# A change to a kernel

A Trainium2 kernel in raw Bass. Each change is traced through the code before it is run; then its result is given, and at the end why.

## The inputs

From the reference program:

~~~python
kernel_name = 'mk_xattn_ffn_d1_seqx_r4_293de5'
~~~

The reference program's inputs, by name, type and shape:

~~~text
x: float32 [2, 512, 512]
ctx_2048: float32 [2, 1024, 512]
L0_xattn_Wq: float32 [512, 512]
L0_xattn_bq: float32 [512]
L0_xattn_Wkv: float32 [512, 1024]
L0_xattn_bkv: float32 [1024]
L0_xattn_Wp: float32 [512, 512]
L0_xattn_bp: float32 [512]
L0_ffn_Wg: float32 [8, 512, 512]
L0_ffn_Wu: float32 [8, 512, 512]
L0_ffn_Wd: float32 [8, 512, 512]
L0_ffn_Wr: float32 [512, 8]
L0_ffn_temperature: float32 [1]
~~~

## The kernel

This version passes the check below. Parts that the changes do not touch are left out, as marked.

~~~python
import concourse.bass as bass
from concourse import mybir
from contextlib import ExitStack
import numpy as np
F32, F16, BF16 = mybir.dt.float32, mybir.dt.float16, mybir.dt.bfloat16
I16, I32 = mybir.dt.int16, mybir.dt.int32
ALU = mybir.AluOpType
ACT = mybir.ActivationFunctionType
AX = mybir.AxisListType
P = 128
T, S, D = 1024, 2048, 512
H, HD = 16, 32
HQ = 8
E, F = 8, 512
HALF = T // 2
DK = D // P
QT, KT = T // P, S // P
SG = S // 512
WS = 64.0
PS = 2.0 ** 14
SUBNORMAL = 2.0 ** 24
Q_BANKS = (4, 5, 7, 3)
LN255 = float(np.log(255.0))
HALVES = (slice(0, 2), slice(2, 4))
PASSES = ((0, 0), (0, 1), (1, 0))
LN_EPS = 1e-5
RSQRT_GUESS = 0x5F3759DF
GOLDEN_CENTER = float(1.0 / np.e)
GOLDEN_LOWER = float(0.5 - np.log(4.0 / 3.0))
GOLDEN_UPPER = 0.5
class Steps:
    def __init__(self, engine, sem, base=0, passed=None):
        self.engine, self.sem, self.base, self.n, self.passed = engine, sem, base, 0, passed
    def mark(self, instruction):
        self.n += 1
        instruction.then_inc(self.sem, 1)
        return self.n
    def after(self, n):
        self.engine.wait_ge(self.sem, self.base + n)
    def link(self, instruction):
        self.mark(instruction)
        self.engine.wait_ge(self.sem, self.base + self.n)
        if self.passed:
            self.passed()
def before(k, n):
    return max(k - n, 0) if isinstance(k, int) else k - n
def xattn_moe(nc, A_x, A_ctx, A_wq, A_bq, A_wkv, A_bkv, A_wp, A_bp, A_wg, A_wu, A_wd, A_wr, A_temp, out):
# ... lines 48 to 51 left out
    x1_rows = nc.dram_tensor("x1_rows", (T, 2 * D), F16, kind="Internal").ap()
    w_rows = [w.rearrange("e (c p) n -> e p c n", p=P) for w in (A_wg, A_wu, A_wd)]
    ctx = ExitStack()
    with ctx:
        def sb(name, shape, dt=F32):
            return ctx.enter_context(nc.sbuf_tensor(name, shape, dt))
        def sem(name):
            return ctx.enter_context(nc.semaphore(name))
# ... lines 60 to 62 left out
        spare = sb("spare", [P, 12288])
        work = sb("work", [P, 13824])
        resid = sb("resid", [P, QT, D])
        values_region = sb("values_region", [P, KT * D // 2])
        def view(region, at, words, dt, pattern=None, **dims):
            v = region[:, at:at + words]
            if dt != F32:
                v = v.bitcast(dt)
            return v.rearrange(pattern, **dims) if pattern else v
        key_parts = view(keys_region, 0, H * S // 4, F16, "p (h k) -> p h k", h=H // 2)
        q_int = view(query_region, 0, H * T // 4, F16, "p (h q) -> p h q", h=H // 2)
        v_int = view(values_region, 0, KT * D // 2, F16, "p (t d) -> p t d", t=KT)
        tok_T = view(token_region, 0, DK * T, F16, "p (k t) -> p k t", k=2 * DK)
        wkv_raw = view(token_region, 0, DK * 2 * D, F32, "p (c n) -> p c n", c=DK)
        wkv_hl = view(query_region, 0, DK * 2 * D, F16, "p (l c n) -> p l c n", l=2, c=DK)
        v_T = view(spare, 0, DK * S, F32, "p (m k) -> p m k", m=DK)
        wq_hl = view(spare, 8192, 2048, F16, "p (l c n) -> p l c n", l=2, c=DK)
        wp_raw = view(spare, 10240, 2048, F32, "p (c n) -> p c n", c=DK)
        ctx_T = view(work, 0, 8192, F16, "p (g s k t) -> p g s k t", g=SG, s=DK, k=2 * DK)
        ctx_raw = view(work, 8192, 2048, F32, "p (s d) -> p s d", s=DK)
        wq_raw = view(work, 8192, 2048, F32, "p (c n) -> p c n", c=DK)
        ctx_hl = view(work, 10240, 2048, F16, "p (s l d) -> p s l d", s=DK, l=2)
        bias_raw = view(work, 12288, 1024, F32, "p (n d) -> p n d", n=2)
        bias_hi = view(work, 13312, 512, F16, "p (n d) -> p n d", n=2)
        k_cut = [view(values_region, 512 * n, 512, F16, "p (h r d) -> p h r d", h=H, r=2) for n in range(2)]
        k_deq = [view(values_region, 1024 + 512 * n, 512, F32, "p (h d) -> p h d", h=H) for n in range(2)]
        k_int = [view(values_region, 2048 + 256 * n, 256, I16, "p (h d) -> p h d", h=H) for n in range(2)]
        x_norm = view(values_region, 2560, 512, F32)
        x_hl = view(values_region, 3072, 512, F16, "p (l d) -> p l d", l=2)
        bp_all = view(values_region, 3584, 512, F32)
        q_cut = [view(work, 12288 + 512 * n, 512, F16, "p (h r d) -> p h r d", h=H, r=2) for n in range(2)]
        q_i16 = [view(work, 13312 + 256 * n, 256, I16, "p (h d) -> p h d", h=H) for n in range(2)]
        v_i16 = view(work, 0, DK * S // 2, I16, "p (m k) -> p m k", m=DK)
        v_T_int = view(work, 4096, DK * S // 2, F16, "p (m k) -> p m k", m=DK)
        p_int = [view(work, 1024 * n, 1024, I16) for n in range(4)]
        p_bits = [view(work, 1024 * n, 1024, F16) for n in range(4)]
        staged = [view(spare, 6144 + 2048 * n, 2048, F32) for n in range(2)]
        p_T = [view(work, 4096 + 1024 * n, 1024, F16, "p (t q) -> p t q", t=KT) for n in range(4)]
        att = view(work, 8192, 512, F32)
        att_hl = view(work, 8704, 512, F16, "p (l d) -> p l d", l=2)
        att_T = view(work, 9216, 512, F16, "p (k t) -> p k t", k=2 * DK)
        q_now = view(work, 9728, 512, F16, "p (h q) -> p h q", h=H // 2)
        wp_hl = view(work, 10240, 2048, F16, "p (l c n) -> p l c n", l=2, c=DK)
        x1 = view(work, 12288, 512, F32)
        x1_norm = view(work, 12800, 512, F32)
        x1_hl = view(work, 13312, 512, F16, "p (l d) -> p l d", l=2)
        g_gt, g_eq = (view(work, 10240 + 512 * n, 512, F32, "p (t a b) -> p t a b", t=QT, a=E) for n in range(2))
        tok_w = view(work, 11264, QT * E * 5 // 2, BF16, "p (t e c) -> p t e c", t=QT, e=E)
        slot = view(work, 11424, QT * E, F32, "p (t e) -> p t e", t=QT)
        masks = view(work, 11488, (QT + 1) * E // 2, BF16)
        mask = masks[:, 0:QT * E].rearrange("p (t e) -> p t e", t=QT)
        w_raw = [view(spare, 2048 * m, 2048, F32, "p (c n) -> p c n", c=DK) for m in range(3)]
        w_hl = [[view(region, at + 2048 * m, 2048, F16, "p (l c n) -> p l c n", l=2, c=DK) for m in range(3)]
                for region, at in ((spare, 6144), (keys_region, 0))]
        y_out = view(keys_region, 6144, 2048, F32, "p (s d) -> p s d", s=DK)
        hid_T = [view(query_region, 2048 * c, 2048, F16, "p (l f t) -> p l f t", l=2, f=DK) for c in range(2)]
        x_sel_T = [view(work, 2048 * c, 2048, F16, "p (s k t) -> p s k t", s=DK, k=2 * DK) for c in range(2)]
        x_sel = [view(work, 4096 + 2048 * c, 2048, F16, "p (s n) -> p s n", s=DK) for c in range(2)]
        select = view(work, 8192, 2048, BF16, "p (t s) -> p t s", t=QT)
        e_work = resid[:, :, :].rearrange("p t d -> p (t d)")
        tanh_g = [view(e_work, 512 * n, 512, F32) for n in range(2)]
        gate_1 = [view(e_work, 1024 + 512 * n, 512, F32) for n in range(2)]
        hidden = [view(e_work, 2048 + 512 * n, 512, F32) for n in range(2)]
        scratch = sb("scratch", [P, P])
        bias_hl = sb("bias_hl", [P, 2, D], F16)
        bias_one = sb("bias_one", [P, P], F16)
        bv_col = sb("bv_col", [P, DK])
        wr_raw = sb("wr_raw", [P, DK, E])
        wr_hl = sb("wr_hl", [P, 2, DK, E], F16)
        temp = sb("temp", [P, 1])
        r_temp = sb("r_temp", [P, 1])
        k_amax, k_step, k_rstep = (sb(n, [P, H]) for n in ("k_amax", "k_step", "k_rstep"))
        v_part = sb("v_part", [P, DK, SG])
        v_amax, v_step, v_rstep, v_fold = (sb(n, [P, DK]) for n in ("v_amax", "v_step", "v_rstep", "v_fold"))
        ln_stats = sb("ln_stats", [P, QT, 6])
        ln_mv = sb("ln_mv", [P, QT, 2])
        ln_a, ln_b = (sb(n, [P, QT]) for n in ("ln_a", "ln_b"))
        ln_rstd = sb("ln_rstd", [P, QT])
        ln_mean = sb("ln_mean", [P, QT])
        q_amax, q_rstep = (sb(n, [P, H]) for n in ("q_amax", "q_rstep"))
        q_quantum = scratch[:, :].rearrange("p (t h) -> p t h", t=QT)
        q_step = sb("q_step", [P, QT, H])
# ... lines 145 to 148 left out
        p_sum = sb("p_sum", [P, H])
        p_rsum = sb("p_rsum", [P, HQ])
        ln1_stats = sb("ln1_stats", [P, 2, 6])
        ln1_mv = sb("ln1_mv", [P, 2])
# ... lines 153 to 160 left out
        earlier = sb("earlier", [P, P], BF16)
        slot_row = sb("slot_row", [P, HALF], F16)
        token = sb("token", [P, 3, QT], I32)
        slot_now = sb("slot_now", [P, QT])
# ... lines 165 to 167 left out
        psum = ctx.enter_context(nc.psum_tensor("psum", [P, 8, 512], F32))
        def bank(b):
            return psum[:, b, :]
# ... lines 171 to 173 left out
        dve_step, act_step, pool_step = sem("dve_step"), sem("act_step"), sem("pool_step")
# ... lines 175 to 182 left out
            sem(n) for n in ("v_full", "v_max_done", "v_scaled", "v_rounded", "v_halved", "vT_in"))
        v_out = [sem(f"v_out{b}") for b in range(2)]
        ln_summed, ln_ready, x_norm_ready, x_hi, x_cut, xT_in, x_biased = (
            sem(n) for n in ("ln_summed", "ln_ready", "x_norm_ready", "x_hi", "x_cut", "xT_in", "x_biased"))
        wq_hi, wq_ready, wp_hi, wp_ready = (
            sem(n) for n in ("wq_hi", "wq_ready", "wp_hi", "wp_ready"))
        q_full = sem("q_full")
        q_out, q_cut_ready, qT_in = ([sem(f"{n}{b}") for b in range(2)] for n in ("q_out", "q_cut_ready", "qT_in"))
        scores_full, scores_taken, bias_made, exp_done = (
            sem(n) for n in ("scores_full", "scores_taken", "bias_made", "exp_done"))
        pv_done = sem("pv_done")
        probsT_in = [sem(f"probsT_in{b}") for b in range(4)]
        att_ready, att_cut, attT_in = (sem(n) for n in ("att_ready", "att_cut", "attT_in"))
        proj_full, proj_out, x1_added, x1T_in = (sem(n) for n in ("proj_full", "proj_out", "x1_added", "x1T_in"))
        att_hi, x1_normed, x1_hi, x1_cut = sem("att_hi"), sem("x1_normed"), sem("x1_hi"), sem("x1_cut")
        q_now_ready, x1_stats, pool_passed = (sem(n) for n in ("q_now_ready", "x1_stats", "pool_passed"))
        deviation_ready = sem("deviation_ready")
        logits_full = sem("logits_full")
        neg_exp, dist_ready, dist_exp = sem("neg_exp"), sem("dist_ready"), sem("dist_exp")
        tri_ready = sem("tri_ready")
        mask_ready, count_full, n_ready = sem("mask_ready"), sem("count_full"), sem("n_ready")
        w_in = [sem(f"w_in{m}") for m in range(3)]
        w_hi = [sem(f"w_hi{m}") for m in range(3)]
        w_ready = [sem(f"w_ready{m}") for m in range(3)]
        select_ready, list_full, slots_ready = sem("select_ready"), sem("list_full"), sem("slots_ready")
        gathered = [[sem(f"gathered{c}{t}") for t in range(DK)] for c in range(2)]
        selT_in = [sem(f"selT_in{c}") for c in range(2)]
        gate_full, up_full, tanh_ready = sem("gate_full"), sem("up_full"), sem("tanh_ready")
        hidden_ready = [sem(f"hidden_ready{b}") for b in range(2)]
        hid_hi, hid_cut, down_full = sem("hid_hi"), sem("hid_cut"), sem("down_full")
        y_ready = [sem(f"y_ready{b}") for b in range(2)]
# ... lines 214 to 218 left out
        def _(sp):
            def passed():
                sp.sem_inc(sp_passed, 1)
            def load_ctx(g):
                sp.dma_start(ctx_raw, ctx_g[bass.ds(g, 1)].rearrange("a p s d -> (a p) s d")).then_inc(ctx_in, 16)
# ... lines 224 to 231 left out
            def transpose_ctx(g):
                for t in range(DK):
                    if t in (0, DK // 2):
                        sp.wait_ge(ctx_cut, 2 * g + t // 2 + 1)
                        passed()
                    sp.dma_start_transpose(ctx_T[:, bass.ds(g, 1), t].rearrange("p a k t -> p (a k) t"),
                                           ctx_hl[:, t].rearrange("p l d -> p (l d)")).then_inc(ctxT_in[t], 16)
            def transpose_keys(i, b):
                sp.wait_ge(k_cut_ready[b], i + 1)
                passed()
                sp.dma_start_transpose(key_parts[:, :, bass.ds(i * 2 * P + b * P, P)], k_cut[b].rearrange("p h r d -> p (h r d)")
                                       ).then_inc(kT_in[b], 16)
            def transpose_x(j):
                sp.wait_ge(x_cut, j + 1)
                passed()
                sp.dma_start_transpose(tok_T[:, :, bass.ds(j * P, P)], x_hl.rearrange("p l d -> p (l d)")).then_inc(xT_in, 16)
            def key_pair(i):
                transpose_keys(i, 0)
                transpose_keys(i, 1)
                transpose_x(i)
# ... lines 252 to 287 left out
            def load_weights(k, e, matrices=range(3)):
                for m in matrices:
                    sp.wait_ge(w_ready[m], k)
                    passed()
                    src = w_rows[m][bass.ds(e, 1)].rearrange("a p c n -> (a p) c n")
                    sp.dma_start(w_raw[m], src).then_inc(w_in[m], 16)
            def transpose_attention(j):
                sp.wait_ge(att_cut, j + 1)
                passed()
                sp.dma_start_transpose(att_T, att_hl.rearrange("p l d -> p (l d)")).then_inc(attT_in, 16)
            def store_rows(j):
                sp.wait_ge(x1_cut, j + 1)
                passed()
                rows = x1_hl.rearrange("p l d -> p (l d)")
                sp.dma_start_transpose(tok_T[:, :, bass.ds(j * P, P)], rows).then_inc(x1T_in, 16)
                sp.dma_start(x1_rows[bass.ds(j * P, P), :], rows).then_inc(rows_stored, 16)
                sp.dma_start(out_rows[bass.ds(j * P, P), :], x1).then_inc(stored, 16)
            def transpose_tile(i, first, after_rows):
                for h in range(H):
                    u = H * i + h
# ... lines 308 to 327 left out
            def transpose_selected(i, par):
                for t in range(DK):
                    sp.wait_ge(gathered[par][t], 16 * i + 16)
                    if t == 0:
                        sp.wait_ge(up_full, DK * before(2 * i + par, 1))
                    passed()
                    sp.dma_start_transpose(x_sel_T[par][:, t], x_sel[par][:, t, :]).then_inc(selT_in[par], 16)
            def experts(k0):
                i0 = k0 // 2
                if k0:
                    load_weights(k0, 0)
                load_weights(k0 + 1, 1)
                transpose_selected(i0, 0)
                with sp.Fori(0, E // 2 - 1) as i:
                    transpose_selected(i + i0, 1)
                    load_weights(2 * i + 2 + k0, 2 * i + 2)
                    transpose_selected(i + 1 + i0, 0)
                    load_weights(2 * i + 3 + k0, 2 * i + 3)
                transpose_selected(E // 2 - 1 + i0, 1)
# ... lines 347 to 353 left out
        def _(pool):
            def passed():
                pool.sem_inc(pool_passed, 1)
            own = Steps(pool, pool_step)
            nc.gpsimd.memset(ln255[:, :], LN255).then_inc(const_ready, 1)
            own.mark(nc.gpsimd.memset(bias_one[:, :], 0.0))
            own.link(nc.gpsimd.memset(bias_hl[:, :, :], 0.0))
            for row in (0, 32):
                own.link(nc.gpsimd.memset(bias_one[row:row + 1, :], 1.0))
# ... lines 363 to 377 left out
            def rsqrt_steps(own, var, y, t):
                own.link(nc.gpsimd.tensor_scalar(var, var, LN_EPS, None, ALU.add))
                own.link(nc.gpsimd.tensor_scalar(y.bitcast(I32), var.bitcast(I32), -0.5, float(RSQRT_GUESS), ALU.mult, ALU.add))
                for _ in range(3):
                    own.link(nc.gpsimd.tensor_tensor(t, y, y, ALU.mult))
                    own.link(nc.gpsimd.tensor_tensor(t, t, var, ALU.mult))
                    own.link(nc.gpsimd.tensor_scalar(t, t, -0.5, 1.5, ALU.mult, ALU.add))
                    own.link(nc.gpsimd.tensor_tensor(y, y, t, ALU.mult))
            def row(j):
                return resid[:, bass.ds(j, 1), :].rearrange("p a d -> p (a d)")
            def keys_low(j):
                for b in range(2):
                    pool.wait_ge(k_hi, 2 * j + b + 1)
                    nc.gpsimd.tensor_tensor(k_cut[b][:, :, 1, :], k_deq[b], k_cut[b][:, :, 0, :], ALU.subtract
                                            ).then_inc(k_cut_ready[b], 1)
            def x_low(j):
                pool.wait_ge(x_hi, j + 1)
                nc.gpsimd.tensor_tensor(x_hl[:, 1, :], x_norm, x_hl[:, 0, :], ALU.subtract).then_inc(x_cut, 1)
                nc.gpsimd.tensor_tensor(row(j), row(j), bp_all, ALU.add).then_inc(x_biased, 1)
            keys_low(0)
            pool.wait_ge(ln_summed, 1)
            own.mark(nc.gpsimd.tensor_copy(ln_mean[:, :], ln_mv[:, :, 0]))
            own.link(nc.gpsimd.tensor_copy(ln_a[:, :], ln_mv[:, :, 1]))
            rsqrt_steps(own, ln_a[:, :], ln_rstd[:, :], ln_b[:, :])
            pool.sem_inc(ln_ready, 1)
            pool.wait_ge(small_in, 64)
            x_low(0)
            with pool.Fori(1, QT) as j:
                keys_low(j)
                x_low(j)
            def queries_now(i, second):
                pairs = slice(DK * second, DK * second + DK)
                nc.gpsimd.tensor_copy(q_now[:, pairs, :], q_int[:, pairs, bass.ds(i * P, P)]).then_inc(q_now_ready, 1)
            norm_steps = 15
            def attention_lo(j):
                pool.wait_ge(att_hi, j + 1)
                nc.gpsimd.tensor_tensor(att_hl[:, 1, :], att, att_hl[:, 0, :], ALU.subtract).then_inc(att_cut, 1)
            def add_rows(j):
                for half in range(2):
                    columns = slice(256 * half, 256 * half + 256)
                    pool.wait_ge(proj_out, 2 * j + half + 1)
                    passed()
                    nc.gpsimd.tensor_tensor(x1[:, columns], x1[:, columns], row(j)[:, columns], ALU.add).then_inc(x1_added, 1)
            def deviation(j):
                add_rows(j)
                pool.wait_ge(x1_stats, j + 1)
                passed()
                own = Steps(pool, pool_step, norm_base + norm_steps * j, passed)
                own.link(nc.gpsimd.tensor_copy(ln1_var[:, :], ln1_mv[:, 1:2]))
                rsqrt_steps(own, ln1_var[:, :], ln1_y[:, :], ln1_t[:, :])
                assert own.n == norm_steps
            def normalise(j):
                deviation(j)
                nc.gpsimd.tensor_scalar(x1_norm, x1, ln1_mv[:, 0:1], ln1_y[:, :], ALU.subtract, ALU.mult).then_inc(x1_normed, 1)
                pool.wait_ge(x1_hi, j + 1)
                nc.gpsimd.tensor_tensor(x1_hl[:, 1, :], x1_norm, x1_hl[:, 0, :], ALU.subtract).then_inc(x1_cut, 1)
            def next_queries(i, second):
                pool.wait_ge(scores_full, 2 * H * (i - 1) + H * (1 + second))
                passed()
                queries_now(i, second)
            pool.wait_ge(wq_ready, 1)
            pool.wait_ge(qT_in[0], 16)
            queries_now(0, 0)
            queries_now(0, 1)
            own.base, own.n = own.base + own.n, 0
            pool.wait_ge(wp_hi, DK)
            for c in range(DK):
                own.link(nc.gpsimd.tensor_scalar(wp_raw[:, c, :], wp_raw[:, c, :], v_fold[:, c:c + 1], None, ALU.mult))
                nc.gpsimd.tensor_tensor(wp_hl[:, 1, c, :], wp_raw[:, c, :], wp_hl[:, 0, c, :], ALU.subtract).then_inc(wp_ready, 1)
            for b in range(2):
                pool.wait_ge(qT_in[b], 16 * QT // 2)
            next_queries(1, 0)
            norm_base = own.base + own.n
            with pool.Fori(0, QT - 2) as j:
                next_queries(j + 1, 1)
                attention_lo(j)
                next_queries(j + 2, 0)
                normalise(j)
            next_queries(QT - 1, 1)
            attention_lo(QT - 2)
            deviation(QT - 2)
            pool.sem_inc(deviation_ready, 1)
            def gather(i, par):
                k = 2 * i + par
                pool.wait_ge(slots_ready, k + 1)
                pool.wait_ge(selT_in[par], 64 * i)
                passed()
                for t in range(DK):
                    nc.gpsimd.indirect_dma_start(
                        x_sel[par][:, t, :], None, x1_rows, bass.IndirectOffsetOnAxis(ap=slot_tok[par][:, t:t + 1], axis=0)
                    ).then_inc(gathered[par][t], 16)
            def scatter(i, par):
                k = 2 * i + par
                for t in range(DK):
                    pool.wait_ge(y_ready[t % 2], 2 * k + t // 2 + 1)
                    if t == 0:
                        for other in y_added:
                            pool.wait_ge(other, 16 * k)
                    passed()
                    nc.gpsimd.indirect_dma_start(
                        out_rows, bass.IndirectOffsetOnAxis(ap=slot_tok[par][:, t:t + 1], axis=0), y_out[:, t, :], None,
                        compute_op=ALU.add).then_inc(y_added[t], 16)
# ... lines 480 to 500 left out
        def _(act):
            def ctx_high(g):
                act.wait_ge(ctx_in, 16 * g + 16)
                for t in range(DK):
                    act.wait_ge(ctxT_in[t], 16 * g)
                act.sem_inc(act_passed, 1)
                for half in HALVES:
                    nc.scalar.activation(ctx_hl[:, half, 0, :], ctx_raw[:, half, :], ACT.Copy).then_inc(ctx_hi, 1)
            def wkv_high(n):
                act.wait_ge(wkv_in[n], 16)
                part = slice(n * D, (n + 1) * D)
                for half in HALVES:
                    nc.scalar.activation(wkv_hl[:, 0, half, part], wkv_raw[:, half, part], ACT.Copy, scale=WS).then_inc(wkv_hi, 1)
            ctx_high(0)
            act.wait_ge(const_ready, 3)
            act.wait_ge(bias_in, 64)
            nc.scalar.activation(bias_hl[0:1, :, :], bias_raw[0:1, :, :], ACT.Copy, scale=WS).then_inc(bias_cut, 1)
            wkv_high(0)
            nc.scalar.activation(bias_hi[32:33, :, :], bias_raw[32:33, :, :], ACT.Copy, scale=WS).then_inc(bias_cut, 1)
# ... lines 520 to 556 left out
            def cut_weights(k, par, m):
                act.wait_ge(w_in[m], 16 * k + 16)
                nc.scalar.activation(w_hl[par][m][:, 0], w_raw[m], ACT.Copy, scale=WS).then_inc(w_hi[m], 1)
            def cut_attention(j):
                act.wait_ge(att_ready, 2 * j + 2)
                nc.scalar.activation(att_hl[:, 0, :], att, ACT.Copy).then_inc(att_hi, 1)
            def cut_rows(j):
                act.wait_ge(x1_normed, j + 1)
                act.wait_ge(x1T_in, 16 * j)
                act.wait_ge(rows_stored, 16 * j)
                nc.scalar.activation(x1_hl[:, 0, :], x1_norm, ACT.Copy).then_inc(x1_hi, 1)
            def take_projection(j, half):
                if half == 0:
                    act.wait_ge(stored, 16 * j)
                act.wait_ge(proj_full, 2 * j + half + 1)
                nc.scalar.activation(x1[:, 256 * half:256 * half + 256], bank(7)[:, 256:512], ACT.Copy, scale=1.0 / PS).then_inc(proj_out, 1)
            def attention_tile(i, first, after_rows):
                for h in range(H):
                    u = H * i + h
                    act.wait_ge(bias_made, u + 1)
                    if not first or h >= 4:
                        act.wait_ge(probsT_in[h % 4], 64 * i + 16 * (h // 4))
                    nc.scalar.activation(p_int[h % 4], staged[h % 2], ACT.Exp, bias=exp_bias[:, h % 2:h % 2 + 1], scale=-1.0,
                                         accum_out=p_sum[:, h:h + 1]).then_inc(exp_done, 1)
                    if h == 1 and after_rows:
                        cut_rows(i - 2)
                    if h == 3 and not first:
                        cut_attention(i - 1)
                    if h in (8, 12) and not first:
                        take_projection(i - 1, h // 12)
# ... lines 587 to 594 left out
            cut_weights(0, 0, 1)
            act.wait_ge(wp_ready, DK)
            cut_weights(0, 0, 2)
            cut_rows(QT - 1)
# ... lines 599 to 606 left out
                def hidden_hi(f):
                    act.wait_ge(hidden_ready[f % 2], 2 * k + f // 2 + 1)
                    nc.scalar.activation(hid_T[par][:, 0, f, :], hidden[f % 2], ACT.Copy).then_inc(hid_hi, 1)
# ... lines 610 to 626 left out
            def experts(k0):
                i0 = k0 // 2
                if k0:
                    for m in range(3):
                        cut_weights(k0, 0, m)
                with act.Fori(0, E // 2 - 1) as i:
                    expert(i + i0, 0, True)
                    expert(i + i0, 1, True)
                expert(E // 2 - 1 + i0, 0, True)
                expert(E // 2 - 1 + i0, 1, False)
# ... lines 637 to 641 left out
        def _(dve):
            own = Steps(dve, dve_step)
            def heads(v):
                return v.rearrange("p (h d) -> p h d", h=H)
            def each(v):
                return v.unsqueeze(2).to_broadcast([P, H, HD])
            def ctx_low(g):
                for n, half in enumerate(HALVES):
                    dve.wait_ge(ctx_hi, 2 * g + n + 1)
                    dve.sem_inc(dve_passed, 1)
                    nc.vector.tensor_tensor(ctx_hl[:, half, 1, :], ctx_raw[:, half, :], ctx_hl[:, half, 0, :], ALU.subtract
                                            ).then_inc(ctx_cut, 1)
            def wkv_low(n):
                part = slice(n * D, (n + 1) * D)
                for m, half in enumerate(HALVES):
                    dve.wait_ge(wkv_hi, 2 * n + m + 1)
                    nc.vector.scalar_tensor_tensor(wkv_hl[:, 1, half, part], wkv_raw[:, half, part], WS, wkv_hl[:, 0, half, part],
                                                   ALU.mult, ALU.subtract).then_inc(wkv_ready, 1)
# ... lines 660 to 666 left out
            def keys(g, t, own):
                b = t % 2
                dve.wait_ge(k_full, 4 * g + t + 1)
                own.link(nc.vector.tensor_reduce(k_amax[:, :], heads(bank(b)), AX.X, ALU.max, apply_absolute_value=True))
                own.link(nc.vector.tensor_scalar(k_step[:, :], k_amax[:, :], 1.0 / 127.0, WS * 1e-8, ALU.mult, ALU.max))
                own.link(nc.vector.reciprocal(k_rstep[:, :], k_step[:, :]))
                nc.vector.tensor_tensor(k_int[b], heads(bank(b)), each(k_rstep[:, :]), ALU.mult).then_inc(k_out[b], 1)
                dve.wait_ge(k_out[b], 2 * g + t // 2 + 1)
                dve.wait_ge(k_cut_ready[b], 2 * g + t // 2)
                nc.vector.tensor_tensor(k_deq[b], k_int[b], each(k_step[:, :]), ALU.mult).then_inc(k_deq_ready, 1)
                dve.wait_ge(k_deq_ready, 4 * g + t + 1)
            def normalise_x(j):
                row = resid[:, bass.ds(j, 1), :].rearrange("p a d -> p (a d)")
                dve.wait_ge(ln_ready, 1)
                dve.wait_ge(x_cut, j)
                dve.sem_inc(dve_passed, 1)
                nc.vector.tensor_scalar(x_norm, row, ln_mean[:, bass.ds(j, 1)], ln_rstd[:, bass.ds(j, 1)],
                                        ALU.subtract, ALU.mult).then_inc(x_norm_ready, 1)
            def x_statistics(n, own):
                dve.wait_ge(x_in[n], 16)
                for t in range(n * QT // 2, (n + 1) * QT // 2):
                    own.mark(nc.vector.bn_stats(ln_stats[:, t, :], resid[:, t, :]))
                if n == 1:
                    dve.wait_ge(dve_step, own.base + own.n)
                    for t in range(QT):
                        ins = nc.vector.bn_aggr(ln_mv[:, t, :], ln_stats[:, t, :])
                    ins.then_inc(ln_summed, 1)
            def key_group(g, base, following, first=False):
                own = Steps(dve, dve_step, base)
                for t in range(DK):
# ... lines 697 to 733 left out
            def query_pair(i, i2):
                own = Steps(dve, dve_step, head + 2 * query_steps * i)
                for b in range(2):
                    q_bank = bank(Q_BANKS[2 * i2 + b])
                    quantum = q_quantum[:, bass.ds(2 * i + b, 1), :].rearrange("p a h -> p (a h)")
                    dve.wait_ge(q_full, 2 * i + b + 1)
                    own.link(nc.vector.tensor_reduce(q_amax[:, :], heads(q_bank), AX.X, ALU.max, apply_absolute_value=True))
                    own.link(nc.vector.tensor_scalar(quantum, q_amax[:, :], q_scale / WS / 127.0, 1e-8, ALU.mult, ALU.max))
# ... lines 742 to 758 left out
            def invert_sums(i, n, own):
                dve.wait_ge(exp_done, H * i + HQ * n + HQ)
                own.mark(nc.vector.reciprocal(p_rsum[:, :], p_sum[:, HQ * n:HQ * n + HQ]))
            def divide(i, n, own):
                dve.wait_ge(dve_step, own.base + own.n)
                dve.wait_ge(pv_done, H * i + HQ * n + HQ)
                if n == 0:
                    dve.wait_ge(att_cut, i)
                these = slice(HQ * n, HQ * n + HQ)
                nc.vector.scalar_tensor_tensor(heads(att)[:, these, :], bank(6 + n)[:, 0:HQ * HD].rearrange("p (h d) -> p h d", h=HQ),
                                               SUBNORMAL, p_rsum[:, :].unsqueeze(2).to_broadcast([P, HQ, HD]), ALU.mult, ALU.mult
                                               ).then_inc(att_ready, 1)
            def add_projection(j, half, source):
                columns = slice(256 * half, 256 * half + 256)
                dve.wait_ge(proj_full, 2 * j + half + 1)
                nc.vector.scalar_tensor_tensor(x1[:, columns], source, 1.0 / PS, resid[:, bass.ds(j, 1), columns].rearrange("p a d -> p (a d)"),
                                               ALU.mult, ALU.add).then_inc(x1_added, 1)
            def half_statistics(j, half, own):
                dve.wait_ge(x1_added, 2 * j + half + 1)
                own.mark(nc.vector.bn_stats(ln1_stats[:, half, :], x1[:, 256 * half:256 * half + 256]))
            def mean_and_variance():
                nc.vector.bn_aggr(ln1_mv[:, :], ln1_stats[:, :, :].rearrange("p n s -> p (n s)")).then_inc(x1_stats, 1)
            def cut_weights(k, par, m):
                dve.wait_ge(w_hi[m], k + 1)
                nc.vector.scalar_tensor_tensor(w_hl[par][m][:, 1], w_raw[m], WS, w_hl[par][m][:, 0],
                                               ALU.mult, ALU.subtract).then_inc(w_ready[m], 1)
            def attention_tile(i, base, first):
                own = Steps(dve, dve_step, base)
                for h in range(H):
                    u = H * i + h
                    if h == 4 and not first:
                        divide(i - 1, 1, own)
                    if h == 12:
                        divide(i, 0, own)
                    if h in (11, 15) and not first:
                        half_statistics(i - 1, h // 15, own)
                        statistics = own.n
                    if h == 0:
                        own.link(nc.vector.tensor_copy(q_step_now[:, :], q_step[:, bass.ds(i, 1), :].rearrange("p a h -> p (a h)")))
                    if not first or h >= 2:
                        dve.wait_ge(exp_done, u - 1)
                    for c in range(2):
                        slot = (2 * h + c) % 3
                        dve.wait_ge(scores_full, 2 * u + c + 1)
                        nc.vector.tensor_scalar(
                            staged[h % 2][:, 1024 * c:1024 * c + 1024], psum[:, 2 * slot:2 * slot + 2, :].rearrange("p b k -> p (b k)"),
                            q_step_now[:, h:h + 1], None, ALU.mult, ALU.min, accum_out=s_low[:, h % 2, c:c + 1]).then_inc(scores_taken, 1)
                    if h == 11 or h == 3 and not first:
                        invert_sums(i if h == 11 else i - 1, h // 11 ^ 1, own)
                    dve.wait_ge(scores_taken, 2 * u + 2)
                    nc.vector.scalar_tensor_tensor(exp_bias[:, h % 2:h % 2 + 1], s_low[:, h % 2, 0:1], s_low[:, h % 2, 1:2], ln255[:, :],
                                                   ALU.min, ALU.add).then_inc(bias_made, 1)
                    if h == 15 and not first:
                        own.after(statistics)
                        dve.sem_inc(dve_passed, 1)
                        mean_and_variance()
                return own.n
# ... lines 816 to 822 left out
            def rows_low(j):
                dve.wait_ge(x1_hi, j + 1)
                nc.vector.tensor_tensor(x1_hl[:, 1, :], x1_norm, x1_hl[:, 0, :], ALU.subtract).then_inc(x1_cut, 1)
            dve.wait_ge(deviation_ready, 1)
            nc.vector.tensor_scalar(x1_norm, x1, ln1_mv[:, 0:1], ln1_y[:, :], ALU.subtract, ALU.mult).then_inc(x1_normed, 1)
            rows_low(QT - 2)
            divide(QT - 1, 1, own)
            dve.wait_ge(att_hi, QT)
            nc.vector.tensor_tensor(att_hl[:, 1, :], att, att_hl[:, 0, :], ALU.subtract).then_inc(att_cut, 1)
            for m in range(2):
                cut_weights(0, 0, m)
# ... lines 834 to 852 left out
            def tokens(v):
                return v.unsqueeze(2).to_broadcast([P, QT, E])
# ... lines 855 to 909 left out
            def select_tokens(own, e, first_slot):
                own.link(nc.vector.tensor_scalar(slot_now[:, :], slot[:, :, bass.ds(e, 1)].rearrange("p t a -> p (t a)"),
                                                 float(-first_slot), None, ALU.add))
                for t in range(QT):
                    ins = nc.vector.tensor_scalar(select[:, t, :], slot_row[:, :], slot_now[:, t:t + 1], None, ALU.is_equal)
                ins.then_inc(select_ready, 1)
            def slots(own, i, par):
                k = 2 * i + par
                dve.wait_ge(list_full, k + 1)
                dve.wait_ge(y_added[DK - 1], 16 * before(k, 1))
                parts = bank(7)[:, 0:5 * DK].rearrange("p (s c) -> p s c", c=5)
                own.link(nc.vector.tensor_reduce(slot_tok_f[:, :], parts[:, :, 0:2], AX.X, ALU.add))
                own.mark(nc.vector.tensor_copy(slot_tok[par][:, :], slot_tok_f[:, :]))
                nc.vector.tensor_reduce(slot_w[par][:, :], parts[:, :, 2:5], AX.X, ALU.add).then_inc(slots_ready, 1)
# ... lines 924 to 927 left out
                def hidden_lo(f):
                    dve.wait_ge(hid_hi, DK * k + f + 1)
                    nc.vector.tensor_tensor(hid_T[par][:, 1, f, :], hidden[f % 2], hid_T[par][:, 0, f, :], ALU.subtract
                                            ).then_inc(hid_cut, 1)
# ... lines 932 to 971 left out
        def _(pe):
            def product(out, lhs, rhs, pieces=range(DK), start=True, stop=True):
                terms = [(c, a, b) for c in pieces for a, b in PASSES]
                for n, (c, a, b) in enumerate(terms):
                    ins = nc.tensor.matmul(out, lhs(a, c), rhs(b, c), start=start and n == 0, stop=stop and n == len(terms) - 1)
                return ins
            def add_bias(out, n):
                return nc.tensor.matmul(out, bias_one[0:33, :], bias_hl[0:33, n, :], start=False, stop=True)
            def keys(g, t):
                b = t % 2
                pe.wait_ge(ctxT_in[t], 16 * g + 16)
                pe.wait_ge(wkv_ready, 2)
                pe.wait_ge(k_out[b], 2 * g + t // 2)
                product(bank(b), lambda a, c: ctx_T[:, bass.ds(g, 1), t, a * DK + c, :].rearrange("p a t -> p (a t)"),
                        lambda b, c: wkv_hl[:, b, c, 0:D], stop=False)
                pe.wait_ge(const_ready, 3)
                pe.wait_ge(bias_ready, 1)
                add_bias(bank(b), 0).then_inc(k_full, 1)
            def values_T(g, t):
                b = t % 2
                for n in range(2, DK):
                    pe.wait_ge(ctxT_in[n], 16 * g + 16)
                pe.wait_ge(wkv_ready, 4)
                pe.wait_ge(v_out[b], 2 * g + t // 2)
                product(bank(2 + b), lambda a, c: wkv_hl[:, a, c, D + t * P:D + t * P + P],
                        lambda b, c: ctx_T[:, bass.ds(g, 1), :, b * DK + c, :].rearrange("p a s t -> p (a s) t")).then_inc(v_full, 1)
# ... lines 998 to 1007 left out
            with pe.Fori(0, QT // 4) as i:
                for n in range(4):
# ... lines 1010 to 1016 left out
                    product(bank(Q_BANKS[n]), lambda a, c: tok_T[:, a * DK + c, bass.ds(t * P, P)], lambda b, c: wq_hl[:, b, c, :], stop=False)
                    add_bias(bank(Q_BANKS[n]), 1).then_inc(q_full, 1)
                for b in range(2):
                    pe.wait_ge(q_out[b], 2 * i + 1)
            for b in range(2):
                pe.wait_ge(kT_in[b], 16 * KT // 2)
            def values(i, h, after=False):
                n = h // HQ
                if h % HQ == 0:
                    pe.wait_ge(att_ready, 2 * i + n)
                if h in (6, 10) and after:
                    pe.wait_ge(proj_out, 2 * (i - 1) + (1 if h == 6 else 2))
                if not after and h == 0:
                    pe.wait_ge(vT_in, 16 * DK)
                pe.wait_ge(probsT_in[h % 4], 64 * i + 16 * (h // 4 + 1))
                at = h % HQ * HD
                for t in range(KT):
                    ins = nc.tensor.matmul(bank(6 + n)[:, at:at + HD], p_T[h % 4][:, t, :],
                                           v_int[:, t, h * HD:h * HD + HD], start=t == 0, stop=t == KT - 1)
                ins.then_inc(pv_done, 1)
            def project(out, j, first, columns):
                if first:
                    pe.wait_ge(wp_ready, DK)
                    pe.wait_ge(attT_in, 16 * j + 16)
                return product(out, lambda a, c: att_T[:, a * DK + c, :], lambda b, c: wp_hl[:, b, c, columns])
            def after_attention(j, h):
                if h in (8, 9, 12, 13):
                    half, piece = (h - 8) // 4, h % 4
                    if piece == 0:
                        pe.wait_ge(proj_out, 2 * j + half)
                    ins = project(bank(7)[:, 256 + piece * P:256 + piece * P + P], j, h == 8,
                                  slice(256 * half + piece * P, 256 * half + piece * P + P))
                    if piece:
                        ins.then_inc(proj_full, 1)
            def scores(i, h, first):
                u = H * i + h
                rows = slice(64 * (h % 2), 64 * (h % 2) + 64)
                if h % (H // 2) == 0:
                    pe.wait_ge(q_now_ready, 2 * i + h // (H // 2) + 1)
                if first and h == 0:
                    for b in range(2):
                        pe.wait_ge(q_out[b], QT // 2)
                for c in range(2):
                    n = 2 * h + c
                    if n >= 3:
                        pe.wait_ge(scores_taken, 2 * u + c - 2)
                    elif not first:
                        pe.wait_ge(scores_taken, 2 * u + c - (1, 1, 4)[n])
                    for piece in (2 * c, 2 * c + 1):
                        ins = nc.tensor.matmul(bank(2 * (n % 3) + piece % 2), q_now[rows, h // 2, :],
                                               key_parts[rows, h // 2, piece * 512:piece * 512 + 512], start=True, stop=True)
                    ins.then_inc(scores_full, 1)
            def attention_tile(i, first):
                for h in range(H):
                    scores(i, h, first)
                    if h >= 4:
                        values(i, h - 4, not first)
                    elif not first:
                        values(i - 1, h - 4 + H, True)
                    if not first:
                        after_attention(i - 1, h)
            attention_tile(0, True)
            with pe.Fori(1, QT) as i:
                attention_tile(i, False)
            def logits(t):
                return product(bank(2)[:, t * E:t * E + E], lambda a, c: tok_T[:, a * DK + c, t * P:t * P + P],
                               lambda b, c: wr_hl[:, b, c, :])
            for h in range(H - 4, H):
                values(QT - 1, h, True)
            pe.wait_ge(scores_taken, 2 * H * QT)
            pe.wait_ge(x1T_in, 16 * (QT - 1))
            for t in range(QT - 1):
                logits(t)
            for half in range(2):
                project(bank(half)[:, 0:256], QT - 1, half == 0, slice(256 * half, 256 * half + 256)).then_inc(proj_full, 1)
            pe.wait_ge(x1T_in, 16 * QT)
            logits(QT - 1).then_inc(logits_full, 1)
            pe.wait_ge(mask_ready, 1)
            nc.tensor.matmul(bank(1)[:, 0:QT * E + E], earlier[:, :], masks, start=True, stop=False)
            for d in range(1, QT + 1):
                ins = nc.tensor.matmul(bank(1)[:, d * E:QT * E + E], ones[:, :], masks[:, 0:(QT + 1 - d) * E],
                                       start=False, stop=d == QT)
            ins.then_inc(count_full, 1)
            def list_slots(i, par, e):
                k = 2 * i + par
                pe.wait_ge(select_ready, k + 1)
                pe.wait_ge(slots_ready, k)
                for s in range(DK):
                    for t in range(QT):
                        ins = nc.tensor.matmul(bank(7)[:, 5 * s:5 * s + 5], select[:, t, s * P:s * P + P],
                                               tok_w[:, t, bass.ds(e, 1), :].rearrange("p a c -> p (a c)"),
                                               start=t == 0, stop=t == QT - 1)
                ins.then_inc(list_full, 1)
            def expert(i, par, e, following):
                k = 2 * i + par
                gate, up, down = w_hl[par]
                pe.wait_ge(selT_in[par], 64 * i + 64)
                for f in range(DK):
                    cols = slice(f * P, f * P + P)
                    if following and f == DK - 1:
                        list_slots(*((i, 1) if par == 0 else (i + 1, 0)), e + 1)
                    pe.wait_ge(hidden_ready[f % 2], 2 * k + f // 2)
# ... lines 1119 to 1127 left out
                def down_product(t, pieces):
                    return product(bank(4 + t % 3), lambda a, d: hid_T[par][:, a, d, t * P:t * P + P],
                                   lambda b, d: down[:, b, d, :], pieces=pieces, start=0 in pieces, stop=DK - 1 in pieces)
# ... lines 1131 to 1141 left out
            def experts(k0):
                i0 = k0 // 2
                list_slots(i0, 0, 0)
                with pe.Fori(0, E // 2 - 1) as i:
                    expert(i + i0, 0, 2 * i, True)
                    expert(i + i0, 1, 2 * i + 1, True)
                expert(E // 2 - 1 + i0, 0, E - 2, True)
                expert(E // 2 - 1 + i0, 1, E - 1, False)
# ... lines 1150 to 1153 left out
_INS = ['x', 'ctx_2048', 'L0_xattn_Wq', 'L0_xattn_bq', 'L0_xattn_Wkv', 'L0_xattn_bkv', 'L0_xattn_Wp', 'L0_xattn_bp',
        'L0_ffn_Wg', 'L0_ffn_Wu', 'L0_ffn_Wd', 'L0_ffn_Wr', 'L0_ffn_temperature']
def kernel(**inputs):
# ... lines 1157 to 1162 left out
    for name in _INS:
        a = _np.ascontiguousarray(inputs[name])
        arrays[f"in_{name}_dram"] = a
        args.append(nc.dram_tensor(f"in_{name}_dram", a.shape, _mybir.dt.from_np(a.dtype), kind="ExternalInput").ap())
    out = nc.dram_tensor("out_0_dram", (2, 512, 512), _mybir.dt.float32, kind="ExternalOutput").ap()
# ... lines 1168 to 1171 left out
~~~

## The check

Each version is built for the chip and then run in the instruction-level simulator with its race detector on. The run must end, and the outputs must be finite and agree with the reference within bounds. A version can fail by a data race, a semaphore race, a deadlock, NaN or inf, wrong values, a read of memory that it has not written, or a refusal by the build. The simulator fills memory that was never written with NaN and refuses most reads of bytes that still belong to an earlier tile. The race detector takes semaphore waits and drains, with what follows from them, as order. Queue order serves between TensorE's matmuls and transposes, except in the row-tile case below; on another engine it does not order a compute instruction's write after an earlier compute instruction's read, whatever the distance. It also counts as data races, when nothing orders them, two engines on one PSUM bank and 32-partition quadrant, reads included; two matmuls from different row tiles of one tiling mode into one bank and quadrant; and two Pool instructions in which different Q7 cores both read or both write the same 16 partitions, the cores being counted from each operand's start partition. A wait on an engine's compute instruction covers its earlier compute instructions. Most reads of SBUF or PSUM bytes last written under another tensor's name are refused, padding included.

## Change 1, to the kernel above

~~~diff
--- before.py
+++ after.py
@@ -101,7 +101,6 @@
         att = view(work, 8192, 512, F32)
         att_hl = view(work, 8704, 512, F16, "p (l d) -> p l d", l=2)
         att_T = view(work, 9216, 512, F16, "p (k t) -> p k t", k=2 * DK)
-        q_now = view(work, 9728, 512, F16, "p (h q) -> p h q", h=H // 2)
         wp_hl = view(work, 10240, 2048, F16, "p (l c n) -> p l c n", l=2, c=DK)
         x1 = view(work, 12288, 512, F32)
         x1_norm = view(work, 12800, 512, F32)
@@ -126,6 +125,7 @@
         scratch = sb("scratch", [P, P])
         bias_hl = sb("bias_hl", [P, 2, D], F16)
         bias_one = sb("bias_one", [P, P], F16)
+        q_now = [view(work, 9728, 512, F16, "p (h q) -> p h q", h=HQ), bias_hl[:, :, :].rearrange("p n (h q) -> p (n h) q", h=HQ // 2)]
         bv_col = sb("bv_col", [P, DK])
         wr_raw = sb("wr_raw", [P, DK, E])
         wr_hl = sb("wr_hl", [P, 2, DK, E], F16)
@@ -195,6 +195,7 @@
         att_ready, att_cut, attT_in = (sem(n) for n in ("att_ready", "att_cut", "attT_in"))
         proj_full, proj_out, x1_added, x1T_in = (sem(n) for n in ("proj_full", "proj_out", "x1_added", "x1T_in"))
         att_hi, x1_normed, x1_hi, x1_cut = sem("att_hi"), sem("x1_normed"), sem("x1_hi"), sem("x1_cut")
+        q_cleared = sem("q_cleared")
         q_now_ready, x1_stats, pool_passed = (sem(n) for n in ("q_now_ready", "x1_stats", "pool_passed"))
         deviation_ready = sem("deviation_ready")
         logits_full = sem("logits_full")
@@ -407,7 +408,13 @@
                 x_low(j)
             def queries_now(i, second):
                 pairs = slice(DK * second, DK * second + DK)
-                nc.gpsimd.tensor_copy(q_now[:, pairs, :], q_int[:, pairs, bass.ds(i * P, P)]).then_inc(q_now_ready, 1)
+                for parity in range(2):
+                    rows = slice(64 * parity, 64 * parity + 64)
+                    nc.gpsimd.tensor_copy(q_now[second][rows, parity:HQ:2, :], q_int[rows, pairs, bass.ds(i * P, P)]).then_inc(q_now_ready, 1)
+            def clear_queries(own, second):
+                for parity in range(2):
+                    rows = slice(64 - 64 * parity, 128 - 64 * parity)
+                    nc.gpsimd.memset(q_now[second][rows, parity:HQ:2, :], 0.0).then_inc(q_cleared, 1)
             norm_steps = 15
             def attention_lo(j):
                 pool.wait_ge(att_hi, j + 1)
@@ -437,8 +444,8 @@
                 queries_now(i, second)
             pool.wait_ge(wq_ready, 1)
             pool.wait_ge(qT_in[0], 16)
+            clear_queries(own, 0)
             queries_now(0, 0)
-            queries_now(0, 1)
             own.base, own.n = own.base + own.n, 0
             pool.wait_ge(wp_hi, DK)
             for c in range(DK):
@@ -446,6 +453,9 @@
                 nc.gpsimd.tensor_tensor(wp_hl[:, 1, c, :], wp_raw[:, c, :], wp_hl[:, 0, c, :], ALU.subtract).then_inc(wp_ready, 1)
             for b in range(2):
                 pool.wait_ge(qT_in[b], 16 * QT // 2)
+            pool.wait_ge(q_full, QT)
+            clear_queries(own, 1)
+            queries_now(0, 1)
             next_queries(1, 0)
             norm_base = own.base + own.n
             with pool.Fori(0, QT - 2) as j:
@@ -1050,9 +1060,10 @@
                         ins.then_inc(proj_full, 1)
             def scores(i, h, first):
                 u = H * i + h
-                rows = slice(64 * (h % 2), 64 * (h % 2) + 64)
                 if h % (H // 2) == 0:
-                    pe.wait_ge(q_now_ready, 2 * i + h // (H // 2) + 1)
+                    pe.wait_ge(q_now_ready, 4 * i + 2 * (h // (H // 2)) + 2)
+                if first and h % HQ == 0:
+                    pe.wait_ge(q_cleared, 2 * (h // HQ) + 2)
                 if first and h == 0:
                     for b in range(2):
                         pe.wait_ge(q_out[b], QT // 2)
@@ -1063,8 +1074,8 @@
                     elif not first:
                         pe.wait_ge(scores_taken, 2 * u + c - (1, 1, 4)[n])
                     for piece in (2 * c, 2 * c + 1):
-                        ins = nc.tensor.matmul(bank(2 * (n % 3) + piece % 2), q_now[rows, h // 2, :],
-                                               key_parts[rows, h // 2, piece * 512:piece * 512 + 512], start=True, stop=True)
+                        ins = nc.tensor.matmul(bank(2 * (n % 3) + piece % 2), q_now[h // HQ][:, h % HQ, :],
+                                               key_parts[:, h // 2, piece * 512:piece * 512 + 512], start=True, stop=True)
                     ins.then_inc(scores_full, 1)
             def attention_tile(i, first):
                 for h in range(H):
~~~

### Trace

1. Hunks in order.
- The view `q_now` at `work` word 9728, shape [P, 8 pairs, 128], is removed.
- `q_now` becomes a list: entry 0 is the same 512 words as [P, 8 heads, 128] F16; entry 1 is `bias_hl` ([P, 2, 512] F16) rearranged to [P, 8, 128].
- New semaphore `q_cleared`.
- `queries_now` issues two Pool copies, partitions 0-63 into even slots and 64-127 into odd slots, each adding 1 to `q_now_ready`. `clear_queries` issues two memsets, each adding 1 to `q_cleared`.
- `clear_queries(own, 0)` precedes `queries_now(0, 0)`; `queries_now(0, 1)` leaves this place.
- After the `qT_in` waits: `pool.wait_ge(q_full, QT)`, `clear_queries(own, 1)`, `queries_now(0, 1)`.
- `scores` waits `q_now_ready` for `4 * i + 2 * (h // 8) + 2`, and `q_cleared` on the first tile.
- The score matmul contracts over 128 partitions instead of 64.

2. Shapes and values. `"p n (h q) -> p (n h) q", h=4` gives q = 128 and 8 slots. Each copy is [64, 4, 128] on both sides, with equal start partitions. Head h = 8·second + s has pair h // 2 and parity s % 2. The copy places pair `4 * second + k` in slot `parity + 2k`, so slot s holds pair 4·second + s // 2 = h // 2, on the rows the old `rows` slice read. The memset for parity 0 zeroes rows 64-127 of even slots, and for parity 1 rows 0-63 of odd slots. Copies and memsets together write every byte of each entry, with no overlap. The other head's keys are multiplied by zero; those rows of `key_parts` were already consumed by the neighbouring head, so they are written and finite. The sums are unchanged.

3. Legality and names. GpSimd memset and copy on SBUF, starting at partition 0 or 64 with 64 partitions and a 128-element contiguous run, touch no PSUM. The stationary operand is [128, 128] F16, the moving [128, 512]. Entry 1 is written and read under the name `bias_hl`, entry 0 under `work`. No space is added.

4. `q_now_ready` counts. Pool order of increments: (0,0) reaches 2, (0,1) 4, (1,0) 6, then the loop: j = 0 gives (1,1) 8 and (2,0) 10; j = 5 gives (6,1) 28 and (7,0) 30; the tail (7,1) gives 32. PE asks: i = 0, h = 0: 2; h = 8: 4; i = 1: 6 and 8; i = 7: 30 and 32. Every value matches the pair it needs. `q_cleared` is asked for 2 at h = 0 and 4 at h = 8, and the two calls supply exactly those.

5. Deadlock from the later `queries_now(0, 1)`? It now follows `wp_hi`, the `qT_in` waits and `q_full >= 8`. PE raises `q_full` eight times (2 trips × 4) before `attention_tile(0, True)`. In the passing code `next_queries(1, 0)` sat behind the same `wp_hi` and `qT_in` waits, but PE needed it only at tile 1; now PE needs this point at tile 0, h = 8. The producers of `wp_hi` and `qT_in` are left out. On ACT, DVE and SP, the printed attention functions contain neither, so nothing printed makes them depend on scores of h >= 8. No cycle shows.

6. Overwriting `bias_hl`. Readers: `add_bias(bank(b), 0)` in `keys` and `add_bias(bank(Q_BANKS[n]), 1).then_inc(q_full, 1)`. The wait `q_full >= 8` is on the last of these matmuls and covers PE's earlier instructions, key biases included. ACT's write of row 0 and the writer of row 32 precede those matmuls through `bias_ready`. This hazard closes on `pool.wait_ge(q_full, QT)`.

7. Later overwrites against PE reads. `next_queries(i, second)` waits `scores_full >= 32(i - 1) + 16(1 + second)`. For (1,0): 16, heads 0-7 of tile 0, the readers of entry 0. For (1,1): 32, heads 8-15. For (7,1): 224, the end of tile 6. Each copy follows its last reader, and also follows the memsets through PE's `q_cleared` wait.

8. Earlier users of `work` 9728-10239. `ctx_raw` and `wq_raw` cover 8192-10239. The memsets come after `pool.wait_ge(wq_ready, 1)` and `pool.wait_ge(qT_in[0], 16)`, the waits that guarded the old copy onto these same bytes, all 128 partitions. The memsets inherit that order. The later user `select` comes after all scores.

9. PSUM. Previously consecutive heads used row tiles 0 and 64; now all score matmuls use the full array, so queue order applies between them, and the bank waits on `scores_taken` are untouched.

10. Neighbours on Pool. The Trainium skill, "GPSIMD Engine Reference", states that core k serves partitions 16k to 16k+15 and that consecutive Pool instructions are no barrier between cores. The check counts cores from each operand's start partition and flags two Pool instructions in which different cores both read or both write the same 16 partitions. Under that counting:
- memset parity 0 starts at partition 64, so core 0 writes partitions 64-79;
- memset parity 1 starts at 0, so core 0 writes 0-15;
- both copies likewise put cores 0-3 on 0-63 or on 64-127.
Among these four, any two on the same partitions use the same cores. `clear_queries` receives `own` but never links, so nothing waits after them on Pool.

11. The full-width neighbours of the first group. After `queries_now(0, 0)` comes only `pool.wait_ge(wp_hi, DK)`, then `tensor_scalar(wp_raw[:, c, :], wp_raw[:, c, :], v_fold[:, c:c + 1], ...)` on 128 partitions from 0. There core 4 reads and writes partitions 64-79. The parity-1 copy has core 0 reading and writing 64-79, and memset parity 0 has core 0 writing them. Does `wp_hi` order them? It would need ACT to have waited on something downstream of `q_now_ready >= 2` or `q_cleared`. Its producer is left out; the printed route from those semaphores runs through PE's scores to `exp_done` in attention, and `wp_hi` appears nowhere in `attention_tile`. No printed wait separates the two instructions. The rule names partitions, not bytes, so different tensors do not excuse the pair.

12. Other places. Before the first memset, `x_low(7)` writes full-width; `qT_in[0] >= 16` follows only the first query transpose, which covers `x_cut` but not the later `x_biased` add by any printed line. Before `clear_queries(own, 1)`, the last `wp_hl` subtract has no Pool wait after it. In the loop, `next_queries(j + 2, 0)` is followed by `add_rows`, whose `proj_out` wait comes from PE at h = 9 of tile j + 1, after `q_now_ready` of only 4(j + 1) + 4, short of that copy's 4(j + 1) + 6. The old copy was full-width, so none of these pairs mixed core assignments.

13. Weighing. Values, names, counts and the `bias_hl` reuse close. The open fault is the first partition-64 Pool instruction without a wait against full-width Pool neighbours, met at `clear_queries(own, 0)` or the `wp_raw` scaling, on every schedule if the rule goes by partitions. If it also required byte overlap, the version would pass. The forecast is a data race between Q7 cores.

Verdict before the run: it fails with a data race (chance of passing: 42 in 100).

### Result

The version failed with a data race.

~~~text
RaceCondition: Serialization hazard (Pool instruction with Q7 core 0 reading SBUF partitions 64-79 then Pool instruction with Q7 core 4 reading SBUF partitions 64-79): the earlier instruction is Pool instruction #79 and engine Pool is only synchronized with Pool instructions through #75 when the current instruction issues; two Q7 cores both reading, or both writing, the same 16 SBUF partitions at the same time can corrupt data and hang the Pool engine (seen on trn2 hardware). Make the Pool engine wait for the earlier instruction's completion before it issues the current one.
Earlier instruction:
I-1005 :  PL TensorCopy out=[dt.float16@work_set+1789056:[[27648, 64], [256, 4], [1, 128]]] in=[dt.float16@query_region_set+524288:[[8192, 64], [1024, 4], [1, 128]]]  update:S[q_now_ready]++1
Current instruction:
I-1007 :  PL TensorScalarPtr wait:S[wp_hi]>=4 out=[dt.float32@spare_set+10240:[[12288, 128], [1, 512]]] in=[dt.float32@spare_set+10240:[[12288, 128], [1, 512]], dt.float32@v_fold_set:[[4, 128], [1, 1]]] op0=AluOpType.mult reverse0=False op1=AluOpType.bypass reverse1=False apply_transpose=False is_tensor_scalar_addr=False is_scalar_tensor_tensor=False is_tensor_tensor_scan=False negate_second_output=False  update:S[pool_step]++1
~~~

## Trying a fix

Step 11 found this pair: Pool #79 (I-1005), the parity-1 copy, has core 0 reading partitions 64-79; I-1007, the `wp_raw` scaling, has core 4 there, synchronized only through #75. Full-width neighbours need waits on both sides of every partition-64 group, loop included, where step 12 stopped short.

~~~diff
--- before.py
+++ after.py
@@ -412,4 +412,5 @@
                     rows = slice(64 * parity, 64 * parity + 64)
                     nc.gpsimd.tensor_copy(q_now[second][rows, parity:HQ:2, :], q_int[rows, pairs, bass.ds(i * P, P)]).then_inc(q_now_ready, 1)
+                pool.wait_ge(q_now_ready, 4 * i + 2 * second + 2)
             def clear_queries(own, second):
                 for parity in range(2):
@@ -455,4 +456,5 @@
                 pool.wait_ge(qT_in[b], 16 * QT // 2)
             pool.wait_ge(q_full, QT)
+            pool.wait_ge(wp_ready, DK)
             clear_queries(own, 1)
             queries_now(0, 1)
@@ -460,8 +462,11 @@
             norm_base = own.base + own.n
             with pool.Fori(0, QT - 2) as j:
+                pool.wait_ge(x1_cut, j)
                 next_queries(j + 1, 1)
                 attention_lo(j)
+                pool.wait_ge(att_cut, j + 1)
                 next_queries(j + 2, 0)
                 normalise(j)
+            pool.wait_ge(x1_cut, QT - 2)
             next_queries(QT - 1, 1)
             attention_lo(QT - 2)
~~~

Each pair of copies now completes before the next full-width Pool instruction, and `wp_ready`, `x1_cut` and `att_cut` finish the full-width writer before the next group. All new waits count increments that Pool has already issued, so they close no cycle. The first memset raised no hazard and stays unchanged. The remaining risk is a fault hidden until now, in the `bias_hl` reuse or in the later wait for `q_full`. Chance of passing: 82 in 100.

The patched version passed the check.

The run confirms that the waits close the reported pair, and it shows no second fault; the patched version was not run on a chip. The patch cures the fault and keeps the whole change. It gives up the overlap of Pool's copies with the Pool instructions before and after them. The wait between `queries_now(0, 1)` and `next_queries(1, 0)` is more than the rule asks, since those copies put the same cores on the same partitions. No run tested the `wp_ready`, `x1_cut` and `att_cut` waits alone. The patch adds no wait before `clear_queries(own, 0)`, where `pool.wait_ge(x_biased, QT)` would make the order explicit.

## Why change 1 failed

The deciding rule comes from the check and the message: cores are counted from each operand's start partition, and two different cores may not both read, or both write, the same 16 partitions unordered. Before the change the copy was full-width, so its cores matched those of the scaling and no wait was needed.

The message says that such pairs can corrupt data and hang the Pool engine, as seen on trn2 hardware.

The trace in hindsight. Steps 10 and 11 decided it.

The result settles both doubts of step 13: byte overlap is not required, and the race is met at the scaling. Step 12's `x_biased` doubt was not reported, and the patched version adds no wait before `clear_queries(own, 0)`, so left-out lines likely order it. Step 12's other two pairs are closed in the patched version by the `wp_ready` and `q_now_ready` waits. The trace did not name the pairs guarded by `x1_cut` and `att_cut`. Nor did it name the parity-1 copy of `next_queries(j + 1, 1)` against `attention_lo(j)`: the `att_hi` wait does not cover that copy, and the `q_now_ready` wait in `queries_now` now does.

Steps 5, 6 and 11 rested on the left-out producers of `wp_hi`, `qT_in` and `bias_ready`, and step 12 on that of `qT_in`.

To carry over. When a change moves the start partition of an operand of a Pool compute instruction, list the Pool instructions before and after it. Where different cores of two of them both read, or both write, the same 16 partitions, check that waits or an explicit drain order the later one after the earlier one's completion, directly or through another engine, even where the tensors differ. A pair in which each such group of partitions falls to the same core needs no such wait for this rule.
